# Two pre-layernorm graph attention layers over 4096 nodes, float32 with residuals

A Trainium2 kernel in Tile, and a series of changes to it. Each change is traced through the code, then its result is given.

The first phase normalises `x`, projects it with TensorE and stores features and target head scores in DRAM, keeping source head scores in SBUF; the second forms the additive-mask softmax per 128-row block and adds the weighted features to `x`. A third phase normalises the result and writes queries, keys and values to DRAM. The last phase walks 64 groups (four head pairs by sixteen 256-query groups) in eight steps each, under `tc.manual_schedule()`. In step s it prefetches the `adj` block of step s + 5, computes masked scores for step s, exponentials for step s - 4, transposes for step s - 9 and weighted sums for step s - 10. Tile slots and their read and write dependencies order the engines, and `finish` and `project` complete each group and output block.

## The reference

~~~python
import numpy as np
import jax
import jax.numpy as jnp
def _softmax(x, axis=-1):
    return jax.nn.softmax(x, axis=axis)
def _gelu(x):
    return jax.nn.gelu(x, approximate=True)
def _silu(x):
    return jax.nn.silu(x)
def _sigmoid(x):
    return jax.nn.sigmoid(x)
def _layernorm(x, axis=-1, eps=1e-5):
    m = jnp.mean(x, axis=axis, keepdims=True)
    v = jnp.var(x, axis=axis, keepdims=True)
    return (x - m) / jnp.sqrt(v + eps)
def _scatter_add(tgt, idx, src, axis=0):
    return tgt.at[idx].add(src)
def _segment_sum(src, seg, n):
    return jax.ops.segment_sum(src, seg, n)
kernel_name = 'mk_adj_preln_d2_adj_512_b33270'
def setup_inputs(seed: int = 0):
    np.random.seed(seed)
    _w = jnp.asarray
    def _rec_inputs():
        import jax
        import jax.numpy as jnp
        _gk = jax.random.key(seed)
        x = -0.0005207 + 1.001 * jax.random.normal(jax.random.fold_in(_gk, 1), (4096, 512), jnp.float32)
        _a = jax.random.bernoulli(jax.random.fold_in(_gk, 2), 0.00195312, (4096, 4096))
        _a = jnp.logical_or(_a, jnp.swapaxes(_a, -1, -2))
        _a = jnp.logical_or(_a, jnp.eye(4096, dtype=bool))
        _af = _a.astype(jnp.float32)
        _af = _af * jax.random.uniform(jax.random.fold_in(_gk, 3), (4096, 4096), jnp.float32, 0.05, 1e+09)
        adj = _af
        return x, adj
    x, adj = _rec_inputs()
    def _L0_gnn_setup():
        import jax, jax.numpy as jnp
        import numpy as np
        N, IN_DIM, H, D = (4096, 512, 8, 64)
        NEG = -1000000000.0
        key = jax.random.key(seed)
        k1, k2, k3, k4, k5, k6 = jax.random.split(key, 6)
        data = jax.random.normal(k1, (N, IN_DIM), dtype=jnp.float32)
        r = jax.random.uniform(k2, (N, N), dtype=jnp.float32)
        connectivity = jnp.where(r < 0.05, 0.0, NEG).astype(jnp.float32)
        lim_w = float(np.sqrt(6.0 / (IN_DIM + H * D)))
        W = jax.random.uniform(k3, (H * D, IN_DIM), jnp.float32, -lim_w, lim_w)
        b = jnp.zeros((H * D,), jnp.float32)
        lim_p = float(np.sqrt(6.0 / (H * D + 1)))
        src_proj = jax.random.uniform(k4, (1, H, D), jnp.float32, -lim_p, lim_p)
        trg_proj = jax.random.uniform(k5, (1, H, D), jnp.float32, -lim_p, lim_p)
        return {'data': data, 'connectivity': connectivity, 'W': W, 'b': b, 'src_proj': src_proj, 'trg_proj': trg_proj}
    _L0_gnn_all = _L0_gnn_setup()
    _L0_gnn_in = {k: v for k, v in _L0_gnn_all.items() if k in ('W', 'b', 'src_proj', 'trg_proj', )}
    del _L0_gnn_all
    def _L1_gnn_setup():
        import jax, jax.numpy as jnp
        import numpy as np
        N = 4096
        INPUT_DIM = 512
        KEY_DIM = 64
        OUT_DIM = 512
        N_HEADS = 8
        def _xavier_normal(key, shape, gain):
            fan_in, fan_out = (shape[-2], shape[-1])
            std = gain * (2.0 / (fan_in + fan_out)) ** 0.5
            return jax.random.normal(key, shape, dtype=jnp.float32) * std
        key = jax.random.key(seed)
        kx, ka, kk, kq, kv, ko = jax.random.split(key, 6)
        gain = 2.0 ** 0.5
        node_matrix = jax.random.normal(kx, (N, INPUT_DIM), dtype=jnp.float32)
        adjacency_matrix = jax.random.randint(ka, (N, N), 0, 2).astype(jnp.float32)
        Wks = _xavier_normal(kk, (N_HEADS, INPUT_DIM, KEY_DIM), gain)
        Wqs = _xavier_normal(kq, (N_HEADS, INPUT_DIM, KEY_DIM), gain)
        Wvs = _xavier_normal(kv, (N_HEADS, INPUT_DIM, KEY_DIM), gain)
        Wo = _xavier_normal(ko, (N_HEADS, KEY_DIM, OUT_DIM), gain)
        return {'node_matrix': node_matrix, 'adjacency_matrix': adjacency_matrix, 'Wks': Wks, 'Wqs': Wqs, 'Wvs': Wvs, 'Wo': Wo}
    _L1_gnn_all = _L1_gnn_setup()
    _L1_gnn_in = {k: v for k, v in _L1_gnn_all.items() if k in ('Wks', 'Wqs', 'Wvs', 'Wo', )}
    del _L1_gnn_all
    return {
        "x": x,
        "adj": adj,
        "L0_gnn_W": _L0_gnn_in["W"],
        "L0_gnn_b": _L0_gnn_in["b"],
        "L0_gnn_src_proj": _L0_gnn_in["src_proj"],
        "L0_gnn_trg_proj": _L0_gnn_in["trg_proj"],
        "L1_gnn_Wks": _L1_gnn_in["Wks"],
        "L1_gnn_Wqs": _L1_gnn_in["Wqs"],
        "L1_gnn_Wvs": _L1_gnn_in["Wvs"],
        "L1_gnn_Wo": _L1_gnn_in["Wo"],
    }
def reference(x, adj, L0_gnn_W, L0_gnn_b, L0_gnn_src_proj, L0_gnn_trg_proj, L1_gnn_Wks, L1_gnn_Wqs, L1_gnn_Wvs, L1_gnn_Wo):
    import jax
    import jax.numpy as jnp
    def _L0_gnn_ref(data, connectivity, W, b, src_proj, trg_proj):
        import jax, jax.numpy as jnp
        import numpy as np
        N, IN_DIM, H, D = (4096, 512, 8, 64)
        NEG = -1000000000.0
        data1 = (data @ W.T + b).reshape(N, H, D)
        src = jnp.einsum('nhd,xhd->nh', data1, src_proj)
        trg = jnp.einsum('nhd,xhd->nh', data1, trg_proj)
        e = src.T[:, :, None] + trg.T[:, None, :]
        e = jnp.where(e >= 0, e, 0.01 * e)
        e = e + connectivity[None, :, :]
        scores = jax.nn.softmax(e, axis=-1)
        out = jnp.einsum('hnm,hmd->hnd', scores, data1.transpose(1, 0, 2))
        out = out.transpose(1, 0, 2).reshape(N, H * D)
        return out
    def _L1_gnn_ref(node_matrix, adjacency_matrix, Wks, Wqs, Wvs, Wo):
        import jax, jax.numpy as jnp
        import numpy as np
        N = 4096
        INPUT_DIM = 512
        KEY_DIM = 64
        OUT_DIM = 512
        N_HEADS = 8
        def _xavier_normal(key, shape, gain):
            fan_in, fan_out = (shape[-2], shape[-1])
            std = gain * (2.0 / (fan_in + fan_out)) ** 0.5
            return jax.random.normal(key, shape, dtype=jnp.float32) * std
        n = adjacency_matrix.shape[0]
        adj = jnp.maximum(adjacency_matrix, jnp.eye(n, dtype=adjacency_matrix.dtype))
        keys = jnp.einsum('nj,hjk->hnk', node_matrix, Wks)
        queries = jnp.einsum('nj,hjk->hnk', node_matrix, Wqs)
        values = jnp.einsum('nj,hjk->hnk', node_matrix, Wvs)
        key_dim = Wks.shape[-1]
        atts = jnp.einsum('hqk,hmk->hqm', queries, keys) / key_dim ** 0.5
        atts = atts - 1e+16 * (1.0 - adj)[None, :, :]
        atts = jax.nn.softmax(atts, axis=-1)
        return jnp.einsum('hqm,hmk,hko->qo', atts, values, Wo)
    h = jnp.maximum(_layernorm(x, axis=-1), 0.0)
    x = x + _L0_gnn_ref(h, adj, L0_gnn_W, L0_gnn_b, L0_gnn_src_proj, L0_gnn_trg_proj)
    h = jnp.maximum(_layernorm(x, axis=-1), 0.0)
    x = x + _L1_gnn_ref(h, adj, L1_gnn_Wks, L1_gnn_Wqs, L1_gnn_Wvs, L1_gnn_Wo)
    return x
_drawn_inputs = setup_inputs
def setup_inputs(seed=0):
    import zlib
    import numpy as np
    out = dict(_drawn_inputs(seed))
    spreads = {'L0_gnn_b': (0.0, 0.1)}
    factors = {}
    for name, (base, spread) in spreads.items():
        noise = np.random.default_rng([zlib.crc32(name.encode()), seed]).standard_normal(out[name].shape)
        drawn = base * np.exp(spread * noise) if base else spread * noise
        out[name] = jnp.asarray(drawn.astype(out[name].dtype))
    for name, factor in factors.items():
        out[name] = (out[name] * factor).astype(out[name].dtype)
    return out
~~~

## The kernel

This version passes the check below.

~~~python
from contextlib import ExitStack
import concourse.bass as bass
import concourse.tile as tile
from concourse import mybir
from concourse._compat import with_exitstack
from concourse.masks import make_identity
F32 = mybir.dt.float32
AF = mybir.ActivationFunctionType
ALU = mybir.AluOpType
AX = mybir.AxisListType
PSUM = bass.MemoryType.PSUM
DRAM = bass.MemoryType.DRAM
P = 128
EPS = 1e-5
SLOPE = 0.01
BIG = 1e16
FMAX = 3.4028234663852886e38
@with_exitstack
def kernel_body(
    ctx: ExitStack,
    tc: tile.TileContext,
    x: bass.AP,
    adj: bass.AP,
    w0: bass.AP,
    b0: bass.AP,
    src_proj: bass.AP,
    trg_proj: bass.AP,
    wks: bass.AP,
    wqs: bass.AP,
    wvs: bass.AP,
    wo: bass.AP,
    out: bass.AP,
):
    nc = tc.nc
    N, DM = x.shape
    H, D = src_proj.shape[1:]
    HD = H * D
    NB = N // P
    KC = DM // P
    HC = HD // P
    HG = H // 2
    GW = HG * D
    RPT = P // H
    assert DM == 512 and HD == 512 and N % 2048 == 0
    const = ctx.enter_context(tc.tile_pool(name="const", bufs=1))
    dram = ctx.enter_context(tc.tile_pool(name="dram", bufs=1, space=DRAM))
    ident = const.tile([P, P], F32, name="ident")
    make_identity(nc, ident)
    eps = const.tile([P, 1], F32, name="eps")
    nc.gpsimd.memset(eps, EPS)
    d1_d = dram.tile([P, NB, HD], F32, name="d1_d")
    trg_d = dram.tile([NB * H, P], F32, name="trg_d")
    x1_d = dram.tile([N, DM], F32, name="x1_d")
    q_d = dram.tile([P, HC, N], F32, name="q_d")
    def normed(pool, xt):
        stats = pool.tile([P, 6], F32, name="stats")
        nc.vector.bn_stats(stats, xt)
        mv = pool.tile([P, 2], F32, name="mv")
        nc.vector.bn_aggr(mv, stats)
        rstd = pool.tile([P, 1], F32, name="rstd")
        nc.scalar.activation(rstd, mv[:, 1:2], AF.Sqrt, bias=eps)
        nc.vector.reciprocal(rstd, rstd)
        hn = pool.tile([P, DM], F32, name="hn")
        nc.vector.tensor_scalar(hn, xt, mv[:, 0:1], rstd, ALU.subtract, ALU.mult)
        return hn
    l0 = ExitStack()
    keep = l0.enter_context(tc.tile_pool(name="l0keep", bufs=1))
    src = keep.tile([P, NB, H], F32, name="src")
    with tc.tile_pool(name="p0c", bufs=1) as pc, tc.tile_pool(name="p0", bufs=3) as pw, tc.tile_pool(
        name="p0t", bufs=3, space=PSUM
    ) as pst, tc.tile_pool(name="p0m", bufs=3, space=PSUM) as psm:
        wn = pc.tile([P, HC, DM], F32, name="wn")
        nc.sync.dma_start(wn, w0.rearrange("(c p) i -> p c i", p=P))
        bb = pc.tile([P, HD], F32, name="bb")
        nc.sync.dma_start(bb, b0.partition_broadcast(P))
        proj = pc.tile([P, 2, HD], F32, name="proj")
        nc.sync.dma_start(proj[:, 0, :], src_proj.rearrange("x h d -> (x h d)").partition_broadcast(P))
        nc.sync.dma_start(proj[:, 1, :], trg_proj.rearrange("x h d -> (x h d)").partition_broadcast(P))
        trg = pc.tile([P, NB, H], F32, name="trg")
        wt = pc.tile([P, KC, HD], F32, name="wt")
        for kc in range(KC):
            tp = pst.tile([P, 512], F32, tag="tp", name="wtp")
            for c in range(HC):
                nc.tensor.transpose(tp[:, bass.ts(c, P)], wn[:, c, bass.ts(kc, P)], ident)
            nc.vector.tensor_copy(wt[:, kc, :], tp)
        for rb in range(NB):
            xt = pw.tile([P, DM], F32, name="xt")
            nc.sync.dma_start(xt, x[bass.ts(rb, P), :])
            hn = normed(pw, xt)
            tp = pst.tile([P, 512], F32, tag="tp", name="htp")
            for kc in range(KC):
                nc.tensor.transpose(tp[:, bass.ts(kc, P)], hn[:, bass.ts(kc, P)], ident)
            hT = pw.tile([P, DM], F32, name="hT")
            nc.scalar.activation(hT, tp, AF.Relu)
            mp = psm.tile([P, HD], F32, name="mp")
            for kc in range(KC):
                nc.tensor.matmul(
                    mp, lhsT=hT[:, bass.ts(kc, P)], rhs=wt[:, kc, :],
                    start=(kc == 0), stop=(kc == KC - 1),
                )
            d1 = pw.tile([P, HD], F32, name="d1")
            nc.vector.tensor_add(d1, mp, bb)
            nc.sync.dma_start(d1_d[:, rb, :], d1)
            pr = pw.tile([P, 2, HD], F32, name="pr")
            for s in range(2):
                nc.gpsimd.tensor_mul(pr[:, s, :], d1, proj[:, s, :])
            for s, dst in ((0, src), (1, trg)):
                nc.vector.tensor_reduce(
                    dst[:, rb, :], pr[:, s, :].rearrange("p (h d) -> p h d", d=D), AX.X, ALU.add
                )
        trg_rows = trg.rearrange("p rb h -> p (rb h)")
        for k in range(NB // RPT):
            tp = pst.tile([P, 512], F32, tag="tp", name="ttp")
            nc.tensor.transpose(tp[:, :P], trg_rows[:, bass.ts(k, P)], ident)
            tt = pw.tile([P, P], F32, name="tt")
            nc.vector.tensor_copy(tt, tp[:, :P])
            nc.sync.dma_start(trg_d[bass.ts(k, P), :], tt)
    HALF = N // 2
    with tc.tile_pool(name="a0k", bufs=1) as pk, tc.tile_pool(name="a0a", bufs=4) as pa, tc.tile_pool(
        name="a0t", bufs=5
    ) as pt, tc.tile_pool(name="a0p", bufs=3) as pp, tc.tile_pool(name="a0s", bufs=3) as psb, tc.tile_pool(
        name="a0tr", bufs=3, space=PSUM
    ) as ptr, tc.tile_pool(name="a0o", bufs=2, space=PSUM) as po:
        def scores0(trg_b, adj_rows, src_col):
            ts_, nm2, sm2 = [], psb.tile([P, 2], F32, name="nm2"), psb.tile([P, 2], F32, name="sm2")
            for f in range(2):
                t = pt.tile([P, HALF], F32, name="t")
                nc.scalar.activation(t, trg_b[:, bass.ts(f, HALF)], AF.Identity, bias=src_col)
                nc.vector.scalar_tensor_tensor(t, t, SLOPE, t, ALU.mult, ALU.max)
                nc.vector.tensor_tensor_reduce(
                    out=t, in0=t, in1=adj_rows[f], scale=-1.0, scalar=FMAX,
                    op0=ALU.add, op1=ALU.min, accum_out=nm2[:, f : f + 1],
                )
                ts_.append(t)
            nm = psb.tile([P, 1], F32, name="nm")
            nc.vector.tensor_reduce(nm, nm2, AX.X, ALU.min)
            for f in range(2):
                nc.scalar.activation(
                    ts_[f], ts_[f], AF.Exp, bias=nm, scale=-1.0, accum_out=sm2[:, f : f + 1]
                )
            return ts_, sm2
        def gather0(g, rb, hh, xt, v, ts_, sm2):
            o = po.tile([P, D], F32, name="o")
            nq = N // 1024
            for q in range(nq):
                tr = ptr.tile([P, 1024], F32, name="tr")
                per = nq // 2
                for j in range(8):
                    nc.tensor.transpose(
                        tr[:, bass.ts(j, P)],
                        ts_[q // per][:, bass.ds((q % per) * 1024 + j * P, P)], ident,
                    )
                pT = pp.tile([P, 1024], F32, name="pT")
                if q % 4 == 3:
                    nc.vector.tensor_copy(pT, tr)
                else:
                    nc.scalar.copy(pT, tr)
                for j in range(8):
                    mb = q * 8 + j
                    nc.tensor.matmul(
                        o, lhsT=pT[:, bass.ts(j, P)], rhs=v[:, mb, bass.ts(hh, D)],
                        start=(mb == 0), stop=(mb == NB - 1),
                    )
            den = psb.tile([P, 1], F32, name="den")
            nc.vector.tensor_reduce(den, sm2, AX.X, ALU.add)
            nc.vector.reciprocal(den, den)
            cols = xt[:, bass.ts(hh, D)]
            nc.vector.scalar_tensor_tensor(cols, o, den, cols, ALU.mult, ALU.add)
            if hh == HG - 1:
                nc.sync.dma_start(x1_d[bass.ts(rb, P), bass.ts(g, GW)], xt)
        pending = None
        for g in range(2):
            trg_b = []
            v = pk.tile([P, NB, GW], F32, name="v")
            for hh in range(HG):
                tb = pk.tile([P, N], F32, tag=f"tb{hh}", name=f"tb{hh}")
                nc.sync.dma_start(
                    tb.rearrange("p (rb n) -> p rb n", n=P),
                    trg_d.rearrange("(rb h) n -> h rb n", h=H)[g * HG + hh].partition_broadcast(P),
                )
                trg_b.append(tb)
            nc.sync.dma_start(v, d1_d[:, :, bass.ts(g, GW)])
            for rb in range(NB):
                halves = []
                for f in range(2):
                    a = pa.tile([P, HALF], F32, name="a")
                    nc.sync.dma_start(a, adj[bass.ts(rb, P), bass.ts(f, HALF)])
                    halves.append(a)
                xt = psb.tile([P, GW], F32, name="xt")
                nc.sync.dma_start(xt, x[bass.ts(rb, P), bass.ts(g, GW)])
                for hh in range(HG):
                    ts_, sm2 = scores0(trg_b[hh], halves, src[:, rb, g * HG + hh : g * HG + hh + 1])
                    if pending is not None:
                        gather0(*pending)
                    pending = (g, rb, hh, xt, v, ts_, sm2)
        gather0(*pending)
    l0.close()
    k_d = dram.tile([P, HC, N], F32, name="k_d")
    v_d = dram.tile([P, NB, HD], F32, name="v_d")
    att_d = dram.tile([N, HD], F32, name="att_d")
    with tc.tile_pool(name="p2c", bufs=1) as pc, tc.tile_pool(name="p2", bufs=2) as pw, tc.tile_pool(
        name="p2b", bufs=2
    ) as pb, tc.tile_pool(name="p2t", bufs=3, space=PSUM) as pst, tc.tile_pool(
        name="p2m", bufs=4, space=PSUM
    ) as psm:
        ws = []
        for nm_, w in (("wk", wks), ("wq", wqs), ("wv", wvs)):
            wt = pc.tile([P, KC, HD], F32, name=nm_)
            for h in range(H):
                nc.scalar.dma_start(
                    wt[:, :, bass.ts(h, D)], w[h].rearrange("(kc p) d -> p kc d", p=P)
                )
            ws.append(wt)
        wk, wq, wv = ws
        for nb in range(N // 512):
            hT = pb.tile([P, KC, 512], F32, name="hT")
            for j in range(4):
                rb = nb * 4 + j
                xt = pw.tile([P, DM], F32, name="xt")
                nc.sync.dma_start(xt, x1_d[bass.ts(rb, P), :])
                hn = normed(pw, xt)
                tp = pst.tile([P, KC, P], F32, name="tp")
                for kc in range(KC):
                    nc.tensor.transpose(tp[:, kc, :], hn[:, bass.ts(kc, P)], ident)
                nc.scalar.activation(hT[:, :, bass.ts(j, P)], tp, AF.Relu)
            qs = pb.tile([P, HC, 512], F32, name="qs")
            ks = pb.tile([P, HC, 512], F32, name="ks")
            for c in range(HC):
                for w, kind in ((wk, 0), (wq, 1)):
                    mp = psm.tile([P, 512], F32, tag="mp", name="mp")
                    for kc in range(KC):
                        nc.tensor.matmul(
                            mp, lhsT=w[:, kc, bass.ts(c, P)], rhs=hT[:, kc, :],
                            start=(kc == 0), stop=(kc == KC - 1),
                        )
                    if kind == 0:
                        nc.vector.tensor_copy(ks[:, c, :], mp)
                    else:
                        nc.scalar.mul(qs[:, c, :], mp, -1.0 / D**0.5)
            nc.sync.dma_start(q_d[:, :, bass.ts(nb, 512)], qs)
            nc.sync.dma_start(k_d[:, :, bass.ts(nb, 512)], ks)
            vs = pb.tile([P, 4, HD], F32, name="vs")
            for j in range(4):
                mp = psm.tile([P, 512], F32, tag="mp", name="mpv")
                for kc in range(KC):
                    nc.tensor.matmul(
                        mp, lhsT=hT[:, kc, bass.ts(j, P)], rhs=wv[:, kc, :],
                        start=(kc == 0), stop=(kc == KC - 1),
                    )
                nc.vector.tensor_copy(vs[:, j, :], mp)
            nc.sync.dma_start(v_d[:, bass.ts(nb, 4), :], vs)
    CH = 1024
    NCH = N // CH
    GR = 2
    NG = NB // GR
    STEPS = GR * NCH
    MB = NB // STEPS
    LEAD = STEPS + 1
    PR = 2 * D
    with tc.tile_pool(name="a1w", bufs=1) as pk, tc.tile_pool(name="a1kv", bufs=NCH) as pkv, tc.tile_pool(
        name="a1a", bufs=9
    ) as pa, tc.tile_pool(name="a1t", bufs=24) as pt, tc.tile_pool(name="a1p", bufs=7) as pp, tc.tile_pool(
        name="a1q", bufs=3
    ) as pq, tc.tile_pool(name="a1x", bufs=1) as px, tc.tile_pool(name="a1s", bufs=12) as psb, tc.tile_pool(
        name="a1sc", bufs=3, space=PSUM
    ) as psc, tc.tile_pool(name="a1tr", bufs=4, space=PSUM) as ptr, tc.tile_pool(
        name="a1o", bufs=1, space=PSUM
    ) as po:
        wot = pk.tile([P, HC, DM], F32, name="wot")
        nc.scalar.dma_start(wot, wo.rearrange("h d o -> (h d) o").rearrange("(c p) o -> p c o", p=P))
        class Group:
            def __init__(self, c, g):
                self.c, self.g = c, g
                self.t = {}
                self.nm = {}
                self.pT = {}
        kv = {c: ([], []) for c in range(HC)}
        def load_keys(c, q):
            k = pkv.tile([P, CH], F32, name="kc")
            nc.sync.dma_start(k, k_d[:, c, bass.ts(q, CH)])
            kv[c][0].append(k)
        def load_values(c, q):
            v = pkv.tile([P, CH // P, PR], F32, name="vc")
            nc.sync.dma_start(v, v_d[:, bass.ts(q, CH // P), bass.ts(c, PR)])
            kv[c][1].append(v)
        def load_queries(G):
            G.q = pq.tile([P, GR * P], F32, name="q")
            nc.sync.dma_start(G.q, q_d[:, G.c, bass.ts(G.g, GR * P)])
        def penalty(G, r, q):
            rb = G.g * GR + r
            a = pa.tile([P, CH], F32, name="a")
            nc.sync.dma_start(a, adj[bass.ts(rb, P), bass.ts(q, CH)])
            if rb * P // CH == q:
                diag = a[:, bass.ds(rb * P - q * CH, P)]
                nc.gpsimd.tensor_scalar(diag, diag, 0.0, None, ALU.max)
                nc.vector.tensor_max(diag, diag, ident)
            nc.gpsimd.tensor_scalar(a, a, 0.0, -1.0, ALU.max, ALU.add)
            nc.gpsimd.tensor_scalar(a, a, -BIG, None, ALU.mult)
            return a
        def scores(G, r, q, half):
            if half == 0:
                G.t[r, q] = [pt.tile([P, CH], F32, name="t") for _ in range(2)]
                if q == 0:
                    G.nm[r] = [psb.tile([P, 2 * NCH], F32, name="nm8") for _ in range(2)]
            ks = kv[G.c][0]
            sc = [psc.tile([P, 512], F32, name="sc") for _ in range(2)]
            for h in range(2):
                nc.tensor.matmul(
                    sc[h],
                    lhsT=G.q[h * D : (h + 1) * D, bass.ts(r, P)],
                    rhs=ks[q][h * D : (h + 1) * D, bass.ts(half, 512)],
                    start=True, stop=True,
                )
            return sc
        def masked(G, r, q, half, sc, a):
            for h in range(2):
                cols = bass.ts(half, 512)
                nc.vector.tensor_tensor_reduce(
                    out=G.t[r, q][h][:, cols], in0=sc[h], in1=a[:, cols], scale=1.0, scalar=FMAX,
                    op0=ALU.add, op1=ALU.min, accum_out=G.nm[r][h][:, 2 * q + half : 2 * q + half + 1],
                )
        def smallest(G, r):
            for h in range(2):
                nm = psb.tile([P, 1], F32, name="nm")
                nc.vector.tensor_reduce(nm, G.nm[r][h], AX.X, ALU.min)
                G.nm[r, h] = nm
            if r == 0:
                G.sm = psb.tile([P, GR * 2, NCH], F32, name="sm")
        def exps(G, r, q):
            for h in range(2):
                t = G.t[r, q][h]
                nc.scalar.activation(
                    t, t, AF.Exp, bias=G.nm[r, h], scale=-1.0, accum_out=G.sm[:, r * 2 + h, q : q + 1]
                )
        def turned(G, i):
            trs = []
            for b in range(MB):
                mb = i * MB + b
                q, at = mb * P // CH, mb * P % CH
                tr = ptr.tile([P, 512], F32, tag="tr", name="tr")
                for h in range(2):
                    for r in range(GR):
                        nc.tensor.transpose(
                            tr[:, bass.ts(h * GR + r, P)], G.t[r, q][h][:, bass.ds(at, P)], ident
                        )
                trs.append(tr)
            return trs
        def taken(G, i, trs, b):
            pT = pp.tile([P, 512], F32, name="pT")
            if b == MB - 1:
                nc.vector.tensor_copy(pT, trs[b])
            else:
                nc.scalar.copy(pT, trs[b])
            G.pT[i, b] = pT
        def weighted(G, i):
            vs = kv[G.c][1]
            if i == 0:
                G.o = po.tile([P, GR * P], F32, name="o")
            for b in range(MB):
                mb = i * MB + b
                q, at = mb * P // CH, mb % (CH // P)
                pT = G.pT.pop((i, b))
                for h in range(2):
                    nc.tensor.matmul(
                        G.o[h * D : (h + 1) * D, :],
                        lhsT=vs[q][:, at, bass.ts(h, D)],
                        rhs=pT[:, bass.ts(h, GR * P)],
                        start=(mb == 0), stop=(mb == NB - 1),
                    )
        def finish(G):
            oT = px.tile([P, GR * P], F32, name="oT")
            nc.scalar.copy(oT, G.o)
            den = psb.tile([P, GR * 2], F32, name="den")
            nc.vector.tensor_reduce(den, G.sm, AX.X, ALU.add)
            nc.vector.reciprocal(den, den)
            back = ptr.tile([P, 512], F32, tag="tr", name="back")
            for r in range(GR):
                nc.tensor.transpose(back[:, bass.ts(r, P)], oT[:, bass.ts(r, P)], ident)
            att = px.tile([P, GR * 2, D], F32, name="att")
            nc.vector.tensor_mul(
                att, back[:, : GR * P].rearrange("p (u d) -> p u d", d=D),
                den.unsqueeze(2).to_broadcast([P, GR * 2, D]),
            )
            nc.sync.dma_start(
                att_d[bass.ts(G.g, GR * P), bass.ts(G.c, PR)].rearrange("(r p) d -> p r d", p=P),
                att.rearrange("p (r h) d -> p r (h d)", h=2),
            )
        def project(rb):
            xt = px.tile([P, DM], F32, name="xt")
            nc.sync.dma_start(xt, x1_d[bass.ts(rb, P), :])
            at = px.tile([P, HD], F32, name="at")
            nc.sync.dma_start(at, att_d[bass.ts(rb, P), :])
            tr = ptr.tile([P, 512], F32, tag="tr", name="atr")
            for c in range(HC):
                nc.tensor.transpose(tr[:, bass.ts(c, P)], at[:, bass.ts(c, P)], ident)
            aT = px.tile([P, HD], F32, name="aT")
            nc.scalar.copy(aT, tr)
            o = ptr.tile([P, 512], F32, tag="tr", name="oo")
            for c in range(HC):
                nc.tensor.matmul(
                    o, lhsT=aT[:, bass.ts(c, P)], rhs=wot[:, c, :], start=(c == 0), stop=(c == HC - 1)
                )
            nc.vector.tensor_add(xt, xt, o)
            nc.sync.dma_start(out[bass.ts(rb, P), :], xt)
        groups = [Group(c, g) for c in range(HC) for g in range(NG)]
        with tc.manual_schedule():
            pens = {}
            def prefetch(n):
                if n < len(groups) * STEPS:
                    G, k = groups[n // STEPS], n % STEPS
                    if k == 0:
                        load_queries(G)
                    pens[n] = penalty(G, k // NCH, k % NCH)
            AHEAD = 5
            for q in range(NCH):
                load_keys(0, q)
                load_values(0, q)
            for n in range(AHEAD):
                prefetch(n)
            for s in range(len(groups) * STEPS + LEAD + 1):
                prefetch(s + AHEAD)
                c, at = divmod(s + NCH - 1, NG * STEPS)
                if 0 < c < HC and at < NCH:
                    load_keys(c, at)
                c, at = divmod(s - LEAD - 1 + STEPS - 3, NG * STEPS)
                if 0 < c < HC and at < STEPS and at % 2 == 0:
                    load_values(c, at // 2)
                make = s < len(groups) * STEPS
                if make:
                    G, k = groups[s // STEPS], s % STEPS
                    r, q = k // NCH, k % NCH
                n = s - LEAD
                turn = 0 <= n < len(groups) * STEPS
                if turn:
                    T, i = groups[n // STEPS], n % STEPS
                    trs = turned(T, i)
                if make:
                    sc = scores(G, r, q, 0)
                if turn:
                    for b in range(MB):
                        taken(T, i, trs, b)
                if make:
                    masked(G, r, q, 0, sc, pens[s])
                if n >= 1:
                    W, w = groups[(n - 1) // STEPS], (n - 1) % STEPS
                    weighted(W, w)
                if make:
                    sc = scores(G, r, q, 1)
                    masked(G, r, q, 1, sc, pens.pop(s))
                    if q == NCH - 1:
                        smallest(G, r)
                e = s - NCH
                if 0 <= e < len(groups) * STEPS:
                    exps(groups[e // STEPS], e % STEPS // NCH, e % STEPS % NCH)
                if n >= 1 and w == STEPS - 1:
                    finish(W)
                    if W.c == HC - 1 and W.g > 0:
                        for r in range(GR):
                            project((W.g - 1) * GR + r)
            for r in range(GR):
                project((NG - 1) * GR + r)
_INS = [
    "x", "adj", "L0_gnn_W", "L0_gnn_b", "L0_gnn_src_proj", "L0_gnn_trg_proj",
    "L1_gnn_Wks", "L1_gnn_Wqs", "L1_gnn_Wvs", "L1_gnn_Wo",
]
def kernel(**inputs):
    import numpy as _np
    import concourse.bacc as _bacc
    import concourse.tile as _tile
    from concourse import mybir as _mybir
    from concourse.bass_utils import run_bass_kernel_spmd as _run
    nc = _bacc.Bacc("TRN2", target_bir_lowering=False, num_devices=1)
    arrays, args = {}, []
    for name in _INS:
        a = _np.ascontiguousarray(inputs[name])
        arrays[f"in_{name}_dram"] = a
        args.append(nc.dram_tensor(f"in_{name}_dram", a.shape, _mybir.dt.from_np(a.dtype), kind="ExternalInput").ap())
    shape = tuple(inputs["x"].shape)
    args.append(nc.dram_tensor("out_0_dram", shape, F32, kind="ExternalOutput").ap())
    with _tile.TileContext(nc) as tc:
        kernel_body(tc, *args)
    r = _run(nc, [arrays], core_ids=[0])
    return r.results[0]["out_0_dram"]
~~~

## The check

Each version is built for the chip and then run in the instruction-level simulator with its race detector on. The run must end, and the outputs must be finite and agree with the reference within bounds. A version can fail by a data race (a PSUM bank conflict among them), a semaphore race, a deadlock, NaN or inf, wrong values, a read of memory that it has not written, or a refusal by the build. The simulator fills memory that was never written with NaN and refuses most reads of bytes that still belong to an earlier tile. Tile gives a tile its slot at its first write; tiles of one tag take their slots in the order in which the code first writes them, while other ready work may be reordered; a deadlock over slots is found when the kernel is built.

## Change 1, to the kernel above

~~~diff
--- before.py
+++ after.py
@@ -257,7 +257,7 @@
     MB = NB // STEPS
     LEAD = STEPS + 1
     PR = 2 * D
-    with tc.tile_pool(name="a1w", bufs=1) as pk, tc.tile_pool(name="a1kv", bufs=NCH) as pkv, tc.tile_pool(
+    with tc.tile_pool(name="a1w", bufs=1) as pk, tc.tile_pool(name="a1kv", bufs=NCH + 1) as pkv, tc.tile_pool(
         name="a1a", bufs=9
     ) as pa, tc.tile_pool(name="a1t", bufs=24) as pt, tc.tile_pool(name="a1p", bufs=7) as pp, tc.tile_pool(
         name="a1q", bufs=3
~~~

The change raises `bufs` of the pool `a1kv` from `NCH` to `NCH + 1`, which gives the tags `kc` and `vc` one more slot each. Two things are to be checked: whether the pools open together in the last phase fit a partition's usable SBUF with both added slots, and whether `load_keys` and `load_values` still take each slot only after the last read of its earlier chunk.

In the last phase, with tiles rounded up to 32 B a partition, `ident` and `eps` take 544 B and `wot` 8,192 B. `kc` and `vc` are 4,096 B each, so five slots of both take 40,960 B. `a` takes 9 × 4,096 B, `t` 24 × 4,096 B, `pT` 7 × 2,048 B, `q` 3 × 1,024 B, the tiles of `a1x` 8,192 B, and the twelve slots of `nm8`, `nm`, `sm` and `den` 1,920 B. The sum is 212,384 B. The Trainium skill's page "SBUF — State Buffer" leaves about 208 KiB, so it fits.

For c = 1, `load_keys(c, at)` runs at s = 125 + q for chunk q, and `scores` last reads old chunk q at s = 124 + q. `load_values(c, at // 2)` runs at s = 133 + 2q, and `weighted` last reads old chunk q at s = 131 + 2q. Each load therefore sees three old and new chunks live beside its own, four of five slots, and waits on no read written after it. New reads begin at s = 128 + q and s = 138 + 2q, after their loads. Later pairs repeat this every 128 steps.

Verdict: it passes the check.

Result: the version passed the check.

## Change 2, to the kernel above

~~~diff
--- before.py
+++ after.py
@@ -273,6 +273,7 @@
                 self.c, self.g = c, g
                 self.t = {}
                 self.nm = {}
+                self.sm = {}
                 self.pT = {}
         kv = {c: ([], []) for c in range(HC)}
         def load_keys(c, q):
@@ -324,13 +325,12 @@
                 nm = psb.tile([P, 1], F32, name="nm")
                 nc.vector.tensor_reduce(nm, G.nm[r][h], AX.X, ALU.min)
                 G.nm[r, h] = nm
-            if r == 0:
-                G.sm = psb.tile([P, GR * 2, NCH], F32, name="sm")
+                G.sm[r, h] = psb.tile([P, NCH], F32, name="sm4")
         def exps(G, r, q):
             for h in range(2):
                 t = G.t[r, q][h]
                 nc.scalar.activation(
-                    t, t, AF.Exp, bias=G.nm[r, h], scale=-1.0, accum_out=G.sm[:, r * 2 + h, q : q + 1]
+                    t, t, AF.Exp, bias=G.nm[r, h], scale=-1.0, accum_out=G.sm[r, h][:, q : q + 1]
                 )
         def turned(G, i):
             trs = []
@@ -370,20 +370,22 @@
         def finish(G):
             oT = px.tile([P, GR * P], F32, name="oT")
             nc.scalar.copy(oT, G.o)
-            den = psb.tile([P, GR * 2], F32, name="den")
-            nc.vector.tensor_reduce(den, G.sm, AX.X, ALU.add)
+            den = psb.tile([P, GR, 2], F32, name="den")
+            for r in range(GR):
+                for h in range(2):
+                    nc.vector.tensor_reduce(den[:, r, h : h + 1], G.sm[r, h], AX.X, ALU.add)
             nc.vector.reciprocal(den, den)
             back = ptr.tile([P, 512], F32, tag="tr", name="back")
             for r in range(GR):
                 nc.tensor.transpose(back[:, bass.ts(r, P)], oT[:, bass.ts(r, P)], ident)
-            att = px.tile([P, GR * 2, D], F32, name="att")
-            nc.vector.tensor_mul(
-                att, back[:, : GR * P].rearrange("p (u d) -> p u d", d=D),
-                den.unsqueeze(2).to_broadcast([P, GR * 2, D]),
-            )
+            att = px.tile([P, GR, PR], F32, name="att")
+            for r in range(GR):
+                for h in range(2):
+                    nc.vector.tensor_scalar_mul(
+                        att[:, r, bass.ts(h, D)], back[:, bass.ds(r * P + h * D, D)], den[:, r, h : h + 1]
+                    )
             nc.sync.dma_start(
-                att_d[bass.ts(G.g, GR * P), bass.ts(G.c, PR)].rearrange("(r p) d -> p r d", p=P),
-                att.rearrange("p (r h) d -> p r (h d)", h=2),
+                att_d[bass.ts(G.g, GR * P), bass.ts(G.c, PR)].rearrange("(r p) d -> p r d", p=P), att
             )
         def project(rb):
             xt = px.tile([P, DM], F32, name="xt")
~~~

The change replaces the group's single `sm` tile by one `sm4` tile per `r` and `h`, and makes `finish` reduce and scale each block and head separately. Two things are to be checked: whether the twelve `sm4` slots keep every sum from `exps` until `finish` reads it, and whether each slice of `back` meets its own `den` column and lands where `att_d` expects it.

`smallest` calls `psb.tile([P, NCH], F32, name="sm4")` per r and h, four tiles a group, and `exps` writes them first. For group j, r = 0 fills its four columns at s = 8j + 4 to 8j + 7 and r = 1 at 8j + 8 to 8j + 11. `finish` reads all four tiles at s = 8j + 17. Group j + 1 has written its own four from 8j + 12 and 8j + 16; group j + 2 starts at 8j + 20. Eight tiles are live in twelve slots, and group j + 3 first needs group j's slots at 8j + 28, after the read.

`weighted` puts head h on rows h * 64 of `G.o` and block r on columns r * 128. Transposing block r leaves head h at `back` columns r * 128 + h * 64, which is `bass.ds(r * P + h * D, D)`. `den[:, r, h : h + 1]` comes from `G.sm[r, h]`, accumulated from `G.t[r, q][h]` with the same queries on the partitions. The four products fill `att`, and `"(r p) d -> p r d"` sends block r to its 128 rows with head h at column h * 64.

Verdict: it passes the check.

Result: the version passed the check.

## Change 3, on top of change 2

~~~diff
--- before.py
+++ after.py
@@ -257,7 +257,7 @@
     MB = NB // STEPS
     LEAD = STEPS + 1
     PR = 2 * D
-    with tc.tile_pool(name="a1w", bufs=1) as pk, tc.tile_pool(name="a1kv", bufs=NCH) as pkv, tc.tile_pool(
+    with tc.tile_pool(name="a1w", bufs=1) as pk, tc.tile_pool(name="a1kv", bufs=NCH + 1) as pkv, tc.tile_pool(
         name="a1a", bufs=9
     ) as pa, tc.tile_pool(name="a1t", bufs=24) as pt, tc.tile_pool(name="a1p", bufs=7) as pp, tc.tile_pool(
         name="a1q", bufs=3
~~~

The change gives the pool `a1kv` `NCH + 1` buffers instead of `NCH`, so `kc` and `vc` each rotate over five slots. Two things are to be checked: whether each `kc` or `vc` slot is reused only after `scores` or `weighted` has finished with its earlier chunk, and whether all SBUF pools live in that phase, with the added slots, stay within the partition's usable bytes.

For pair c, `load_keys(c, at)` writes chunk q at s = 128c - 3 + q. The previous pair's `scores` last reads its chunk q one step earlier, at s = 128c - 4 + q. When new chunk q is written, old chunks 0 to q are done, so 3 - q old and q + 1 new chunks are live: four of five slots. `load_values` writes chunk q at s = 128c + 5 + 2q, two steps after `weighted` last reads old chunk q at 128c + 3 + 2q, which gives the same count of four for `vc`. A slot passes on only after its earlier tile's reads, and all of those are written ahead of the load, so no wait is circular.

Per partition, with tiles rounded up to 32 B, the constants take 544 B, `wot` 8,192, `kc` and `vc` 40,960, `a` 36,864, `t` 98,304, `pT` 14,336, `q` 3,072 and `a1x` 8,192. `nm8`, `nm`, `sm4` and `den` take 12 × 128 = 1,536 B. The total of 212,000 B stays below the about 208 KiB left of 224 KiB after 16 KiB of descriptor scratch.

Verdict: it passes the check.

Result: the version passed the check.

## Change 4, on top of change 2

~~~diff
--- before.py
+++ after.py
@@ -275,16 +275,21 @@
                 self.nm = {}
                 self.sm = {}
                 self.pT = {}
-        kv = {c: ([], []) for c in range(HC)}
-        def load_keys(c, q):
-            k = pkv.tile([P, CH], F32, name="kc")
-            nc.sync.dma_start(k, k_d[:, c, bass.ts(q, CH)])
-            kv[c][0].append(k)
-        def load_values(c, q):
-            v = pkv.tile([P, CH // P, PR], F32, name="vc")
-            nc.sync.dma_start(v, v_d[:, bass.ts(q, CH // P), bass.ts(c, PR)])
-            kv[c][1].append(v)
-        def load_queries(G):
+        kv = {}
+        def load_pair(c):
+            ks, vs = [], []
+            for q in range(NCH):
+                k = pkv.tile([P, CH], F32, name="kc")
+                nc.sync.dma_start(k, k_d[:, c, bass.ts(q, CH)])
+                ks.append(k)
+            for q in range(NCH):
+                v = pkv.tile([P, CH // P, PR], F32, name="vc")
+                nc.sync.dma_start(v, v_d[:, bass.ts(q, CH // P), bass.ts(c, PR)])
+                vs.append(v)
+            kv[c] = ks, vs
+        def load_group(G):
+            if G.g == 0:
+                load_pair(G.c)
             G.q = pq.tile([P, GR * P], F32, name="q")
             nc.sync.dma_start(G.q, q_d[:, G.c, bass.ts(G.g, GR * P)])
         def penalty(G, r, q):
@@ -411,22 +416,13 @@
                 if n < len(groups) * STEPS:
                     G, k = groups[n // STEPS], n % STEPS
                     if k == 0:
-                        load_queries(G)
+                        load_group(G)
                     pens[n] = penalty(G, k // NCH, k % NCH)
             AHEAD = 5
-            for q in range(NCH):
-                load_keys(0, q)
-                load_values(0, q)
             for n in range(AHEAD):
                 prefetch(n)
             for s in range(len(groups) * STEPS + LEAD + 1):
                 prefetch(s + AHEAD)
-                c, at = divmod(s + NCH - 1, NG * STEPS)
-                if 0 < c < HC and at < NCH:
-                    load_keys(c, at)
-                c, at = divmod(s - LEAD - 1 + STEPS - 3, NG * STEPS)
-                if 0 < c < HC and at < STEPS and at % 2 == 0:
-                    load_values(c, at // 2)
                 make = s < len(groups) * STEPS
                 if make:
                     G, k = groups[s // STEPS], s % STEPS
~~~

The change loads all key and value chunks of a head pair in `load_pair`, called from `load_group` when `prefetch` reaches the pair's first group, replacing the staggered loads. Two things are to be checked: whether the `NCH` slots of `kc` can be released by `scores` when `load_pair` writes them, and whether those of `vc` can be released by `weighted` at that same point.

Pair c = 1 starts with group 16, so `prefetch` meets n = 128 at s = 123 and `load_pair` writes its first `kc` there. Pair 0's chunks hold all 4 slots, and `scores` still reads chunk 3 at s = 123 and chunks 0 to 3 at s = 124 to 127. The first slot opens only after s = 124.

Under `tc.manual_schedule()` each engine keeps the written order. By the Trainium skill's page "DMA: Bandwidth & Descriptors", a DMA's wait happens on its issuing sequencer, so the `adj` load of n = 128 stands behind `kc` on `nc.sync`. That block has rb = 0 and q = 0, so `nc.vector.tensor_max(diag, diag, ident)` waits for it, with `masked` of s = 123 behind it. Half 0 holds two `sc` slots, half 1's first matmul takes the third, and the second finds none. TensorE never reaches s = 124, so chunk 0 is never released.

`weighted` reads old `vc` chunk 0 until s = 131, so `vc` is a second fault. Its loads follow those of `kc` on `nc.sync`, so `kc` stops first.

Verdict: it deadlocks.

Result: the version deadlocked.

~~~text
DeadlockException: Deadlock detected!
Tile kc_34381 (needed by I-34382, InstDMACopy from kernel.py::283) is waiting for a slot of tag 'kc' (without tag= or offset=, a tile's tag is its name) of pool 'a1kv' (bufs=4); all of that tag's slots are held by kc_27206, kc_27208, kc_27210, kc_27212.
Tile sc_34450 (needed by I-34452, InstMatmult from kernel.py::314) is waiting for a slot of tag 'sc' (without tag= or offset=, a tile's tag is its name) of pool 'a1sc' (bufs=3); all of that tag's slots are held by sc_34427, sc_34428, sc_34449.
If the tiles on a line above must be live at the same time, raise bufs= for their tag or give some of them another tag.
  line 478, in kernel: with _tile.TileContext(nc) as tc:
~~~

## Change 5, on top of change 3

~~~diff
--- before.py
+++ after.py
@@ -275,16 +275,21 @@
                 self.nm = {}
                 self.sm = {}
                 self.pT = {}
-        kv = {c: ([], []) for c in range(HC)}
-        def load_keys(c, q):
-            k = pkv.tile([P, CH], F32, name="kc")
-            nc.sync.dma_start(k, k_d[:, c, bass.ts(q, CH)])
-            kv[c][0].append(k)
-        def load_values(c, q):
-            v = pkv.tile([P, CH // P, PR], F32, name="vc")
-            nc.sync.dma_start(v, v_d[:, bass.ts(q, CH // P), bass.ts(c, PR)])
-            kv[c][1].append(v)
-        def load_queries(G):
+        kv = {}
+        def load_pair(c):
+            ks, vs = [], []
+            for q in range(NCH):
+                k = pkv.tile([P, CH], F32, name="kc")
+                nc.sync.dma_start(k, k_d[:, c, bass.ts(q, CH)])
+                ks.append(k)
+            for q in range(NCH):
+                v = pkv.tile([P, CH // P, PR], F32, name="vc")
+                nc.sync.dma_start(v, v_d[:, bass.ts(q, CH // P), bass.ts(c, PR)])
+                vs.append(v)
+            kv[c] = ks, vs
+        def load_group(G):
+            if G.g == 0:
+                load_pair(G.c)
             G.q = pq.tile([P, GR * P], F32, name="q")
             nc.sync.dma_start(G.q, q_d[:, G.c, bass.ts(G.g, GR * P)])
         def penalty(G, r, q):
@@ -411,22 +416,13 @@
                 if n < len(groups) * STEPS:
                     G, k = groups[n // STEPS], n % STEPS
                     if k == 0:
-                        load_queries(G)
+                        load_group(G)
                     pens[n] = penalty(G, k // NCH, k % NCH)
             AHEAD = 5
-            for q in range(NCH):
-                load_keys(0, q)
-                load_values(0, q)
             for n in range(AHEAD):
                 prefetch(n)
             for s in range(len(groups) * STEPS + LEAD + 1):
                 prefetch(s + AHEAD)
-                c, at = divmod(s + NCH - 1, NG * STEPS)
-                if 0 < c < HC and at < NCH:
-                    load_keys(c, at)
-                c, at = divmod(s - LEAD - 1 + STEPS - 3, NG * STEPS)
-                if 0 < c < HC and at < STEPS and at % 2 == 0:
-                    load_values(c, at // 2)
                 make = s < len(groups) * STEPS
                 if make:
                     G, k = groups[s // STEPS], s % STEPS
~~~

The change moves the key and value loads of a head pair into `load_pair`, run by `load_group` at the pair's first prefetch, with `NCH + 1` buffers in `a1kv`. Two things are to be checked: whether every `vc` slot that `load_pair` needs has had its last `weighted` read issued by then, and whether every `kc` slot it needs has had its last `scores` read issued.

`load_pair(1)` runs in `prefetch(128)` at s = 123. `weighted` trails by ten steps, so group 14 from w = 1 and all of group 15 are still to read pair 0's four `vc` chunks; chunk 0 is last read at s = 131. The fifth slot takes the first new `vc` and the second has none, which is a fault. All `vc` loads, however, stand after the `kc` loads on `nc.sync`.

`scores` has yet to read chunk 3 at s = 123 and chunks 0 to 3 at s = 124 to 127. The first new `kc` takes the fifth slot; the second needs chunk 0's, free only after s = 124.

`tc.manual_schedule()` keeps each engine's written order, so the `adj` load of n = 128 queues behind that `kc` load. Its block is diagonal (rb = 0, q = 0), so `nc.vector.tensor_max(diag, diag, ident)` waits for it on VectorE's FIFO queue, ahead of `masked` for s = 123. Half 0 keeps two of three `sc` slots, half 1's first matmul takes the third, and its second waits. TensorE cannot reach s = 124, and the circle closes.

Verdict: it deadlocks.

Result: the version deadlocked.

~~~text
DeadlockException: Deadlock detected!
Tile kc_34383 (needed by I-34384, InstDMACopy from kernel.py::283) is waiting for a slot of tag 'kc' (without tag= or offset=, a tile's tag is its name) of pool 'a1kv' (bufs=5); all of that tag's slots are held by kc_27206, kc_27208, kc_27210, kc_27212, kc_34381.
Tile sc_34450 (needed by I-34452, InstMatmult from kernel.py::314) is waiting for a slot of tag 'sc' (without tag= or offset=, a tile's tag is its name) of pool 'a1sc' (bufs=3); all of that tag's slots are held by sc_34427, sc_34428, sc_34449.
If the tiles on a line above must be live at the same time, raise bufs= for their tag or give some of them another tag.
  line 478, in kernel: with _tile.TileContext(nc) as tc:
~~~
